# A change to a kernel

A Trainium2 kernel in raw Bass for eight cores. Each change is traced through the code before it is run; then its result is given, and at the end why.

## The inputs

From the reference program:

~~~python
kernel_name = 'mk_prb_d1_jaxref_2048_6b2b9b'
def setup_inputs(seed: int = 0):
    np.random.seed(seed)
    _w = jnp.asarray
    def _L0_attn_setup():
        import jax, jax.numpy as jnp
        import numpy as np
        B, S, DM = (2, 2048, 2048)
        H, KVH, HD = (16, 4, 128)
        REP = H // KVH
        ROPE_BASE = 10000.0
        EPS = 1e-06
        def _rope_tables(seq_len, dim):
            inv_freq = 1.0 / ROPE_BASE ** (jnp.arange(0, dim, 2, dtype=jnp.float32) / dim)
            t = jnp.arange(seq_len, dtype=jnp.float32)
            freqs = jnp.outer(t, inv_freq)
            emb = jnp.concatenate([freqs, freqs], -1)
            return (jnp.cos(emb), jnp.sin(emb))
        def _rotate_half(x):
            d = x.shape[-1] // 2
            return jnp.concatenate([-x[..., d:], x[..., :d]], axis=-1)
        key = jax.random.key(seed)
        k0, k1, k2, k3, k4 = jax.random.split(key, 5)
        w = lambda k, o, i: jax.random.normal(k, (o, i), jnp.float32) * (1.0 / np.sqrt(i))
        return {'x': jax.random.normal(k0, (B, S, DM), jnp.float32), 'Wq': w(k1, H * HD, DM), 'Wk': w(k2, KVH * HD, DM), 'Wv': w(k3, KVH * HD, DM), 'Wo': w(k4, DM, H * HD)}
    _L0_attn_in = _L0_attn_setup()
    def _L0_ffn_setup():
        import jax, jax.numpy as jnp
        import numpy as np
        E = 8
        TOP_K = 2
        H = 2048
        I = 1408
        SI = 5632
        key = jax.random.key(seed)
        ks = jax.random.split(key, 9)
        s = lambda fan_in: 1.0 / np.sqrt(fan_in)
        return {'hidden_states': jax.random.normal(ks[0], (4, 2048, H), dtype=jnp.float32), 'router_w': jax.random.normal(ks[1], (E, H), dtype=jnp.float32) * s(H), 'w_gate': jax.random.normal(ks[2], (E, H, I), dtype=jnp.float32) * s(H), 'w_up': jax.random.normal(ks[3], (E, H, I), dtype=jnp.float32) * s(H), 'w_down': jax.random.normal(ks[4], (E, I, H), dtype=jnp.float32) * s(I), 'sw_gate': jax.random.normal(ks[5], (H, SI), dtype=jnp.float32) * s(H), 'sw_up': jax.random.normal(ks[6], (H, SI), dtype=jnp.float32) * s(H), 'sw_down': jax.random.normal(ks[7], (SI, H), dtype=jnp.float32) * s(SI), 'shared_gate_w': jax.random.normal(ks[8], (H,), dtype=jnp.float32) * s(H)}
    _L0_ffn_in = _L0_ffn_setup()
    _d = {
        "L0_attn_x": _L0_attn_in["x"],
        "L0_attn_Wq": _L0_attn_in["Wq"],
        "L0_attn_Wk": _L0_attn_in["Wk"],
        "L0_attn_Wv": _L0_attn_in["Wv"],
        "L0_attn_Wo": _L0_attn_in["Wo"],
        "L0_ffn_router_w": _L0_ffn_in["router_w"],
        "L0_ffn_w_gate": _L0_ffn_in["w_gate"],
        "L0_ffn_w_up": _L0_ffn_in["w_up"],
        "L0_ffn_w_down": _L0_ffn_in["w_down"],
        "L0_ffn_sw_gate": _L0_ffn_in["sw_gate"],
        "L0_ffn_sw_up": _L0_ffn_in["sw_up"],
        "L0_ffn_sw_down": _L0_ffn_in["sw_down"],
        "L0_ffn_shared_gate_w": _L0_ffn_in["shared_gate_w"],
    }
    _x0 = _d["L0_attn_x"]
    _d["L0_attn_x"] = jax.random.normal(jax.random.fold_in(jax.random.key(seed), 1), (4, 2048, 2048), dtype=_x0.dtype)
    del _x0
    return _d
~~~

## The kernel

This version passes the check below. Parts that the changes do not touch are left out, as marked.

~~~python
import contextlib
import numpy as np
import concourse.bass as bass
import concourse.mybir as mybir
from concourse.bass_utils import run_bass_kernel_spmd
F32 = mybir.dt.float32
BF16 = mybir.dt.bfloat16
I32 = mybir.dt.int32
AF = mybir.ActivationFunctionType
ALU = mybir.AluOpType
AX = mybir.AxisListType
B, S, DM = 4, 2048, 2048
H, KVH, HD = 16, 4, 128
NT = 1024
TCH = NT // 128
ICH = DM // 128
NE, IFF, SI = 8, 1408, 5632
IFCH = IFF // 128
NUNIT = 12
LN_EPS = 1e-5
ATT_EPS = 1e-6
ROPE_BASE = 10000.0
N_PK, N_Q, N_K = 2 * KVH, 2 * H, 2 * KVH
ROPE_LAG = 3
VM = 384
NFULL = 2 * NT // VM
def visit_sizes():
    sizes = [VM] * NFULL
    j = NFULL
    while True:
        worst = max([min(VM - 1, (2 * NT - VM * full) // (j - full + 1))
                     for full in range(NFULL + 1) if 1 <= j - full + 1 <= NE])
        if worst <= 0:
            return sizes
        sizes.append((worst + 7) // 8 * 8)
        j += 1
        if j - NFULL + 1 > NE:
            return sizes
VSIZE = visit_sizes()
NV = len(VSIZE)
VSUB = [(n + 127) // 128 for n in VSIZE]
VROW = [128 * sum(VSUB[:j]) for j in range(NV + 1)]
NSLOT = VROW[NV]
NU = SI // IFF
PIECE = 2048
THIRD = [(0, 4), (4, 8), (8, 11)]
NRING = 11
RATE = 0.325
def make_schedule():
    routed = [("rx", 0, s) for s in range(VSUB[0])]
    for j in range(NV):
        routed += [("rg", j, i) for i in range(IFCH)]
        for ft in range(4):
            routed.append(("rd", j, ft))
            if j + 1 < NV and ft < VSUB[j + 1]:
                routed.append(("rx", j + 1, ft))
    shared = []
    for u in range(NU):
        shared += [("sg", u, i) for i in range(IFCH)] + [("sd", u, ft) for ft in range(4)]
    def cost(step):
        kind, a, _ = step
        if kind == "rx":
            return 2.0, 0.0
        if kind == "rg":
            return 32 * max(VSIZE[a] / 2.25, 60.0) / 1000, 2.1
        if kind == "rd":
            return VSUB[a] * IFCH * 0.228, 2.88
        return (14.6, 2.1) if kind == "sg" else (20.1, 2.88)
    order, took, moved = [], 0.0, 0.0
    ri = si = 0
    while ri < len(routed):
        us, mb = cost(routed[ri])
        if (si and moved + mb <= RATE * 1000 * (took + us) / 1000 + 6.0) or si >= len(shared) - 9:
            order.append(routed[ri])
            ri += 1
        else:
            us, mb = cost(shared[si])
            order.append(shared[si])
            si += 1
        took += us
        moved += mb
    ct = 0
    while si < len(shared):
        if shared[si] == ("sd", NU - 1, 0):
            order += [("cb", c, 0) for c in range(ct, TCH)]
            ct = TCH
        order.append(shared[si])
        si += 1
        for _ in range(2):
            if ct < TCH:
                order.append(("cb", ct, 0))
                ct += 1
    return order
SCHED = make_schedule()
STEP_GROUPS = [{"rx": 2, "rg": 2, "rd": VSUB[a] if k == "rd" else 0, "sg": 4, "sd": 4, "cb": 0}[k] for k, a, _ in SCHED]
STEP_PIECES = [{"rx": 0, "rg": 2, "rd": 3, "sg": 2, "sd": 3, "cb": 0}[k] for k, _, _ in SCHED]
GROUP0 = [sum(STEP_GROUPS[:n]) for n in range(len(SCHED) + 1)]
PIECE0 = [sum(STEP_PIECES[:n]) for n in range(len(SCHED) + 1)]
PIECE_READ = []
for _n, (_k, _a, _b) in enumerate(SCHED):
    _g = GROUP0[_n]
    if _k == "rg":
# ... lines 103 to 105 left out
    elif _k in ("rd", "sd"):
        PIECE_READ += [GROUP0[_n + 1]] * 3
LAST_ROUTED = max(n for n, s in enumerate(SCHED) if s[0] == "rd")
C_E8, C_LT, C_CE7, C_JV, C_RW, C_EI, C_CT = 0, 8, 72, 80, 80 + NV, 80 + 2 * NV, 88 + 2 * NV
N_CONST = 88 + 2 * NV + 34
def build_program():
    nc = bass.Bass("TRN2", target_bir_lowering=False, dynamic_dma_scratch_size=4096)
    d_x = nc.dram_tensor("x_main", [NT, DM], F32, kind="ExternalInput")
    d_xp = nc.dram_tensor("x_prefix", [NT, DM], F32, kind="ExternalInput")
    d_wq = nc.dram_tensor("wq_oc", [H * 128, DM], F32, kind="ExternalInput")
    d_wk = nc.dram_tensor("wk_oc", [KVH * 128, DM], F32, kind="ExternalInput")
    d_wv = nc.dram_tensor("wv_p", [128, ICH * 512], F32, kind="ExternalInput")
    d_wo = nc.dram_tensor("wo_fq", [4 * 128, 16 * 512], F32, kind="ExternalInput")
    d_rtT = nc.dram_tensor("rtT", [128, ICH * NE], F32, kind="ExternalInput")
    d_wgu = nc.dram_tensor("w_gate_up", [NE * IFCH * 2 * 128, PIECE], F32, kind="ExternalInput")
    d_wda = nc.dram_tensor("w_down_a", [NE * 4 * 2 * 128, PIECE], F32, kind="ExternalInput")
    d_wdb = nc.dram_tensor("w_down_b", [NE * 4 * 128, 1536], F32, kind="ExternalInput")
    d_swgu = nc.dram_tensor("sw_gate_up", [NU * IFCH * 2 * 128, PIECE], F32, kind="ExternalInput")
    d_swda = nc.dram_tensor("sw_down_a", [NU * 4 * 2 * 128, PIECE], F32, kind="ExternalInput")
    d_swdb = nc.dram_tensor("sw_down_b", [NU * 4 * 128, 1536], F32, kind="ExternalInput")
    d_sgT = nc.dram_tensor("sgT", [128, ICH], F32, kind="ExternalInput")
    d_cos = nc.dram_tensor("cosT", [128, NT], F32, kind="ExternalInput")
    d_sin = nc.dram_tensor("sinT", [128, NT], F32, kind="ExternalInput")
    d_cosp = nc.dram_tensor("cosTp", [128, NT], F32, kind="ExternalInput")
    d_sinp = nc.dram_tensor("sinTp", [128, NT], F32, kind="ExternalInput")
    d_mask = nc.dram_tensor("maskJI", [128, 128], F32, kind="ExternalInput")
    d_id32 = nc.dram_tensor("id32", [128, 128], F32, kind="ExternalInput")
    d_rmat = nc.dram_tensor("rmat", [128, 128], F32, kind="ExternalInput")
    d_tri = nc.dram_tensor("tri", [128, 128], F32, kind="ExternalInput")
    d_const = nc.dram_tensor("route_const", [128, N_CONST], F32, kind="ExternalInput")
    d_pmask = nc.dram_tensor("pmask", [128, 1], F32, kind="ExternalInput")
    d_out = nc.dram_tensor("out", [NT, DM], F32, kind="ExternalOutput")
    d_xn = nc.dram_tensor("xn_rows", [NT, DM], BF16, kind="Internal")
    d_xg = nc.dram_tensor("x_slots", [NSLOT, DM], BF16, kind="Internal")
    d_y = nc.dram_tensor("y_slots", [NSLOT, DM], F32, kind="Internal")
    OA = nc.alloc_sbuf_tensor("OA", [128, TCH * DM], F32)
    XN = nc.alloc_sbuf_tensor("XN", [128, ICH * NT], BF16)
    A1 = nc.alloc_sbuf_tensor("A1", [128, 16 * NT], BF16)
    KV = nc.alloc_sbuf_tensor("KV", [128, KVH * NT + TCH * KVH * 129], BF16)
    KV32 = KV.bitcast(F32)
    KTOK = nc.alloc_sbuf_tensor("KTOK", [128, KVH * 128], BF16)
    STS = nc.alloc_sbuf_tensor("STS", [128, KVH * 129], BF16)
    STS32 = nc.alloc_sbuf_tensor("STS32", [128, KVH * 129], F32)
    U = nc.alloc_sbuf_tensor("U", [128, 5632], F32)
    UB = U.bitcast(BF16)
    U32I = U.bitcast(I32)
    WA = nc.alloc_sbuf_tensor("WA", [128, 12288], BF16)
    WA32 = WA.bitcast(F32)
    GS = nc.alloc_sbuf_tensor("GS", [128, 2 * 512], F32)
    GSB = GS.bitcast(BF16)
    MASK = nc.alloc_sbuf_tensor("MASK", [128, 128], F32)
    ID32 = nc.alloc_sbuf_tensor("ID32", [128, 128], F32)
    IDB = nc.alloc_sbuf_tensor("IDB", [128, 128], BF16)
    RMAT = nc.alloc_sbuf_tensor("RMAT", [128, 128], BF16)
    PMASK = nc.alloc_sbuf_tensor("PMASK", [128, 1], F32)
    RT32 = nc.alloc_sbuf_tensor("RT32", [128, ICH * NE], F32)
    SGT = nc.alloc_sbuf_tensor("SGT", [128, ICH], BF16)
    YST = nc.alloc_sbuf_tensor("YST", [128, 4 * 512], F32)
    YSTB = YST.bitcast(BF16)
    GSR = nc.alloc_sbuf_tensor("GSR", [128, 2 * VM], F32)
    TRI = nc.alloc_sbuf_tensor("TRI", [128, 128], BF16)
    ONES = nc.alloc_sbuf_tensor("ONES", [128, 128], BF16)
    RC = nc.alloc_sbuf_tensor("RC", [128, N_CONST], F32)
    MSK = nc.alloc_sbuf_tensor("MSK", [128, TCH * NE], BF16)
    SLOT = nc.alloc_sbuf_tensor("SLOT", [128, 2 * TCH], I32)
    SIG = nc.alloc_sbuf_tensor("SIG", [128, TCH], F32)
    AM = nc.alloc_sbuf_tensor("AM", [128, 2 * 128], BF16)
    STAT = nc.alloc_sbuf_tensor("STAT", [128, 16 * 8], F32)
    T2 = nc.alloc_sbuf_tensor("T2", [128, 32], F32)
    DEN = nc.alloc_sbuf_tensor("DEN", [128, 16], F32)
    LG = nc.alloc_sbuf_tensor("LG", [128, TCH * NE], F32)
    TOP = nc.alloc_sbuf_tensor("TOP", [128, 256], F32)
    TRASH = nc.alloc_sbuf_tensor("TRASH", [128, 2048], BF16)
    CSB = TRASH
    PS = [nc.alloc_psum_tensor("ps%d" % i, [128, 512], F32) for i in range(7)]
    PT = nc.alloc_psum_tensor("pt", [128, 1024], BF16)
    def oa(ct, lo=0, hi=DM):
        return OA[:, ct * DM + lo:ct * DM + hi]
    def xslot(k):
        return WA32[:, (k % 3) * 2048:(k % 3 + 1) * 2048]
    def uslot(k, lo=0, hi=2048):
        return U[:, (k % 2) * 2048 + lo:(k % 2) * 2048 + hi]
    def lnT(t, ct, q):
        return bass.AP(t, (q * 4) * NT + ct * 128, [[t.shape[1], 128], [NT, 4], [1, 128]])
    A1_32 = A1.bitcast(F32)
    def kf(lo, hi):
        return KV[:, lo:hi]
    def vt(lo, hi):
        return KV[:, KVH * NT + lo:KVH * NT + hi]
    HR0 = IFCH * NT
    IDX0 = 5120
    def piece(n, width=PIECE):
        k = n % NRING
        return UB[:, k * PIECE:k * PIECE + width] if k < 5 else WA[:, (k - 5) * PIECE:(k - 5) * PIECE + width]
    def xrow(n):
        return TRASH[:, :] if n % 2 == 0 else KV[:, 6144:8192]
    STG = UB[:, 8192:10240]
    def yrow(k):
        return KV32[:, 0:2048] if k == 0 else A1_32[:, HR0 // 2:HR0 // 2 + 2048]
    def rope_item(n):
        if n < N_PK:
            oc, tt, t, kind = n // 2, n % 2, KV, "pk"
        elif n < N_PK + N_Q:
            oc, tt, t, kind = (n - N_PK) // 2, n % 2, A1, "q"
        else:
            oc, tt, t, kind = (n - N_PK - N_Q) // 2, n % 2, KV, "k"
        return kind, oc, tt, t[:, oc * NT + tt * 512:oc * NT + tt * 512 + 512]
    def head(h, c):
        return A1[:, h * NT + c * 128:h * NT + c * 128 + 128]
    def g3(t, col):
        return bass.AP(t, col, [[t.shape[1], 128], [NE, TCH], [1, NE]])
    def gbc(t, col):
        return bass.AP(t, col, [[t.shape[1], 128], [1, TCH], [0, NE]])
    def ev_v(qc, main, q):
        return 6 * qc + (3 + q if main else 1 + q // 2)
    def ev_a(qc, main, q):
        return 6 * qc + (3 + q if main else 1 + q // 2)
    def bc(t, col, s1, n1, s2, n2):
        return bass.AP(t, col, [[t.shape[1], 128], [s1, n1], [s2, n2]])
    NUM_BANK = [1, 4, 2, 3]
    RBANK = [0, 1, 4]
    PAIRS = [[2, 3], [5, 6]]
    st = contextlib.ExitStack()
    with st:
        def sem(name):
            return st.enter_context(nc.semaphore(name))
# ... lines 232 to 234 left out
        s_init = sem("state_zeroed")
# ... lines 236 to 249 left out
        s_ktp, s_ktev = sem("k_transposed"), sem("k_tok_evicted")
        s_smm, s_sacc = sem("state_mm"), sem("state_added")
        s_stcp = sem("state_copied")
# ... lines 253 to 262 left out
        s_piece = [sem("piece%d_loaded" % i) for i in range(NRING)]
        s_grp = sem("ffn_groups_mm")
        s_sil, s_h, s_dev = sem("silu_done"), sem("h_done"), sem("down_added")
        s_xrow = [sem("x_row%d_loaded" % i) for i in range(2)]
        s_xe, s_rsil, s_rh, s_yev = sem("x_evicted"), sem("r_silu_done"), sem("r_h_done"), sem("y_evicted")
        s_yst = [sem("y_store%d_done" % i) for i in range(4)]
        s_yg, s_cb = [sem("y_gather%d_done" % i) for i in range(2)], sem("combined")
        s_out = sem("stored")
        WO_IN = []
        for c in range(1, TCH, 2):
            for fq in (0, 1):
                for ct in (c - 1, c):
                    WO_IN.append((fq, ct))
        def prog_tensor(t):
# ... lines 277 to 308 left out
            def project(n, w_no, src):
                _, oc, tt, _ = rope_item(n)
                base = (w_no % 2) * 2048
                t.wait_ge(s_pw[w_no % 2], 16 * (w_no // 2 + 1))
                if n >= 4:
                    t.wait_ge(s_pev, n - 3)
                for ic in range(ICH):
                    ins = t.matmul(PS[n % 4][:, :], WA[:, base + ic * 128:base + (ic + 1) * 128],
                                   src[:, ic * NT + tt * 512:ic * NT + tt * 512 + 512],
                                   start=(ic == 0), stop=(ic == ICH - 1))
                ins.then_inc(s_pmm, 1)
            def rotate(n):
                t.wait_ge(s_pev, n + 1)
                if n >= 2:
                    t.wait_ge(s_rotev, n - 1)
                t.matmul(PS[4 + n % 2][:, :], RMAT[:, :], rope_item(n)[3],
                         start=True, stop=True).then_inc(s_rot, 1)
            def v_project(first, src):
                t.wait_ge(s_vw, 16)
                for ct in range(TCH):
                    if ct >= 2:
                        t.wait_ge(s_vev, first + ct - 1)
                    for ic in range(ICH):
                        ins = t.matmul(PS[ct % 2][:, :], src[:, ic * NT + ct * 128:ic * NT + ct * 128 + 128],
                                       WA[:, 4096 + ic * 512:4096 + (ic + 1) * 512],
                                       start=(ic == 0), stop=(ic == ICH - 1))
                    ins.then_inc(s_vmm, 1)
            def state(k, c):
                for g in range(KVH):
                    ins = t.transpose(PT[:, g * 128:(g + 1) * 128], kf(g * NT + c * 128, g * NT + c * 128 + 128),
                                      IDB[:, :])
                ins.then_inc(s_ktp, 1)
                t.wait_ge(s_ktev, k + 1)
                for g in range(KVH):
                    if k:
                        t.wait_ge(s_sacc, 4 * (k - 1) + g + 1)
                    t.matmul(PS[NUM_BANK[g]][:, 0:129], KTOK[:, g * 128:(g + 1) * 128],
                             vt(c * KVH * 129 + g * 129, c * KVH * 129 + (g + 1) * 129),
                             start=True, stop=True).then_inc(s_smm, 1)
# ... lines 348 to 360 left out
            for c in range(TCH):
                if c:
                    t.wait_ge(s_ktev, c)
                state(c, c)
            t.wait_ge(s_sacc, 4 * TCH)
# ... lines 366 to 388 left out
            def wo_in(w):
                fq, ct = WO_IN[w]
                t.wait_ge(s_wow[fq], 64)
                t.wait_ge(s_fev_v, ct + 1)
                t.wait_ge(s_fev_a, ct + 1)
                if w:
                    t.wait_ge(s_woev, w)
                wt = UB if fq == 0 else WA
                for cc in range(16):
                    ins = t.matmul(PS[5][:, :], head(cc, ct), wt[:, cc * 512:(cc + 1) * 512],
                                   start=(cc == 0), stop=(cc == 15))
                ins.then_inc(s_wo, 1)
# ... lines 401 to 403 left out
            def scores(c, h):
                n = c * H + h
                if n >= 2:
                    t.wait_ge(s_am, n - 1)
                t.matmul(PS[0 if h % 2 == 0 else 6][:, 0:128],
                         kf((h // KVH) * NT + c * 128, (h // KVH) * NT + c * 128 + 128),
                         head(h, c), start=True, stop=True).then_inc(s_ab, 1)
# ... lines 411 to 460 left out
            def loaded(n):
                t.wait_ge(s_piece[n % NRING], 16 * (n // NRING + 1))
            def routed_x(xs, sub, n):
                t.wait_ge(s_xrow[xs % 2], 16 * (xs // 2 + 1))
                for hh in range(2):
                    if xs or hh:
                        t.wait_ge(s_xe, 2 * xs + hh)
                    for k in range(8):
                        ic = hh * 8 + k
                        ins = t.transpose(PT[:, k * 128:(k + 1) * 128], xrow(xs)[:, ic * 128:(ic + 1) * 128],
                                          IDB[:, :])
                    ins.then_inc(s_grp, 1)
            def routed_gate_up(j, i, n, p):
                k, nt = j * IFCH + i, VSIZE[j]
                if i == 0:
                    t.wait_ge(s_xe, 2 * sum(VSUB[:j + 1]))
                    if j:
                        t.wait_ge(s_yev, 4 * sum(VSUB[:j]))
                loaded(p)
                if k >= 2:
# ... lines 481 to 494 left out
            def routed_down(j, ft, n, p):
                t.wait_ge(s_rh, IFCH * (j + 1))
                for k in range(3):
                    loaded(p + k)
# ... lines 499 to 525 left out
            def shared_down(u, ft, n, p):
                if ft == 0:
                    t.wait_ge(s_h, 2 * IFCH * (u + 1))
                for k in range(3):
                    loaded(p + k)
# ... lines 531 to 554 left out
                elif kind == "sd":
                    shared_down(a, b, n, p)
        def prog_vector(v):
            v.memset(bass.AP(KV, KVH * NT + 128, [[KV.shape[1], 128], [129, TCH * KVH], [1, 1]]), 1.0)
            v.memset(ONES[:, :], 1.0)
            v.memset(YST[:, :], 0.0).then_inc(s_zt, 1)
            v.memset(STS32[:, :], 0.0).then_inc(s_init, 1)
            def variance(idx):
                s0 = idx * 8
                v.tensor_scalar(STAT[:, s0 + 2:s0 + 3], STAT[:, s0:s0 + 1], 1.0 / DM, None, ALU.mult)
                v.tensor_scalar(STAT[:, s0 + 4:s0 + 5], STAT[:, s0 + 1:s0 + 2], 1.0 / DM, None, ALU.mult)
                v.drain()
                v.tensor_tensor(STAT[:, s0 + 3:s0 + 4], STAT[:, s0 + 2:s0 + 3], STAT[:, s0 + 2:s0 + 3], ALU.mult)
                v.drain()
                v.tensor_tensor(STAT[:, s0 + 4:s0 + 5], STAT[:, s0 + 4:s0 + 5], STAT[:, s0 + 3:s0 + 4], ALU.subtract)
                v.drain()
                v.tensor_scalar(STAT[:, s0 + 4:s0 + 5], STAT[:, s0 + 4:s0 + 5], LN_EPS, None,
                                ALU.add).then_inc(s_var, 1)
            def normalize(qc, main):
                s0 = ((TCH if main else 0) + qc) * 8
                v.wait_ge(s_rstd, 2 * qc + main + 1)
                if main and qc:
                    v.wait_ge(s_rmm, qc)
                src = oa(qc) if main else xslot(qc)
                dst = uslot(qc) if main else xslot(qc)
                v.tensor_scalar(dst, src, STAT[:, s0 + 2:s0 + 3], STAT[:, s0 + 6:s0 + 7],
                                ALU.subtract, ALU.mult).then_inc(s_xn, 1)
            for pc in range(TCH + 2):
                if pc >= 2:
                    qc = pc - 2
                    normalize(qc, 0)
                    for q in (0, 2):
                        v.wait_ge(s_tp, 8 * qc + q + 1)
                        v.tensor_copy(lnT(A1, qc, q), PS[q % 2][:, 0:512]).then_inc(s_ev_v, 1)
                    normalize(qc, 1)
                    for q in range(4):
# ... lines 591 to 601 left out
                if pc < TCH:
                    v.wait_ge(s_xm[pc], 16)
                    v.reduce_sum(STAT[:, (TCH + pc) * 8:(TCH + pc) * 8 + 1], oa(pc), axis=AX.X).then_inc(s_sum_v, 1)
                if 1 <= pc <= TCH:
                    v.wait_ge(s_sq, 2 * pc - 1)
# ... lines 607 to 612 left out
            def first_of(eq, eq_col):
                v.tensor_tensor(T1, eq, bc(RC, C_E8, 0, TCH, 1, NE), ALU.mult)
                v.drain()
                v.reduce_max(T2[:, 16:24], g3(TOP, 192), axis=AX.X)
                v.drain()
                v.tensor_tensor(eq, T1, gbc(T2, 16), ALU.is_equal)
                v.drain()
# ... lines 620 to 633 left out
            v.tensor_tensor(MSK[:, :], EQ1, EQ2, ALU.add).then_inc(s_cmb, 1)
            v.tensor_tensor(T2[:, 16:24], T2[:, 8:16], T2[:, 0:8], ALU.subtract).then_inc(s_d2, 1)
            v.wait_ge(s_e2, 1)
            v.tensor_scalar(T2[:, 16:24], T2[:, 24:32], 1.0, None, ALU.add)
# ... lines 638 to 641 left out
            def assign_slots():
                R_N, R_Q, R_QM, R_R, R_B, R_QT, R_RV, R_START = 0, 8, 16, 24, 32, 40, 48, 56
                R_DA, R_DB, R_EV, R_BQ, R_P, R_T, R_S = 64, 72, 80, 96, 112, 192, 320
                def row8(col):
                    return YST[:, col:col + NE]
# ... lines 647 to 714 left out
            def rope(n):
                kind, oc, tt, d = rope_item(n)
                v.wait_ge(s_csm if kind != "pk" else s_csp, 32)
                v.wait_ge(s_pev, n + 1)
                if n:
# ... lines 720 to 726 left out
                v.drain()
                v.tensor_scalar(GSB[:, 512:1024], GSB[:, 0:512], 0.0, None, ALU.min).then_inc(s_rmin, 1)
                v.drain()
                v.tensor_scalar(GSB[:, 0:512], GSB[:, 0:512], 0.0, None, ALU.max)
                v.wait_ge(s_rexp, n + 1)
                v.drain()
                if kind == "pk":
                    v.tensor_tensor(GSB[:, 0:512], GSB[:, 0:512], GSB[:, 512:1024], ALU.add)
                    v.drain()
                    v.tensor_scalar(d, GSB[:, 0:512], PMASK[:, 0:1], None, ALU.mult).then_inc(s_rfin, 1)
                else:
                    v.tensor_tensor(d, GSB[:, 0:512], GSB[:, 512:1024], ALU.add).then_inc(s_rfin, 1)
            def v_evict(first):
                for ct in range(TCH):
                    v.wait_ge(s_vmm, first + ct + 1)
                    v.tensor_copy(bass.AP(KV, KVH * NT + ct * KVH * 129, [[KV.shape[1], 128], [129, KVH], [1, 128]]),
                                  PS[ct % 2][:, :]).then_inc(s_vev, 1)
            def state_add(k):
                for g in range(KVH):
                    v.wait_ge(s_smm, 4 * k + g + 1)
                    v.tensor_tensor(STS32[:, g * 129:(g + 1) * 129], STS32[:, g * 129:(g + 1) * 129],
                                    PS[NUM_BANK[g]][:, 0:129], ALU.add).then_inc(s_sacc, 1)
# ... lines 749 to 758 left out
            def wo_add(w):
                fq, ct = WO_IN[w]
                v.wait_ge(s_wo, w + 1)
                v.tensor_tensor(oa(ct, fq * 512, (fq + 1) * 512), oa(ct, fq * 512, (fq + 1) * 512),
                                PS[5][:, :], ALU.add).then_inc(s_woev, 1)
            def mask(c, h):
                n = c * H + h
                v.wait_ge(s_ab, n + 1)
                if n >= 2:
                    v.wait_ge(s_num, n - 1)
                v.tensor_tensor(AM[:, (h % 2) * 128:(h % 2) * 128 + 128],
                                PS[0 if h % 2 == 0 else 6][:, 0:128], MASK[:, :], ALU.mult).then_inc(s_am, 1)
            for c in range(TCH):
                mask(c, 0)
# ... lines 773 to 789 left out
                v.tensor_copy(bass.AP(A1, c * 128, [[A1.shape[1], 128], [NT, 8], [1, 128]]),
                              PT[:, :]).then_inc(s_fev_v, 1)
            for w in range(12, 16):
                wo_add(w)
# ... lines 794 to 801 left out
            def routed_x(xs, j, sub, g):
                cols = min(128, VSIZE[j] - sub * 128)
                for hh in range(2):
                    v.wait_ge(s_grp, g + hh + 1)
                    v.tensor_copy(bass.AP(KV, hh * 8 * VM + sub * 128, [[KV.shape[1], 128], [VM, 8], [1, cols]]),
                                  bass.AP(PT, 0, [[PT.shape[1], 128], [128, 8], [1, cols]])).then_inc(s_xe, 1)
            def routed_h(j, i, g):
                k, nt = j * IFCH + i, VSIZE[j]
                v.wait_ge(s_rsil, k + 1)
                v.wait_ge(s_grp, g + 2)
                v.tensor_tensor(A1[:, HR0 + i * VM:HR0 + i * VM + nt], GSR[:, (k % 2) * VM:(k % 2) * VM + nt],
                                PS[RBANK[(2 * k + 1) % 3]][:, 0:nt], ALU.mult).then_inc(s_rh, 1)
            def shared_h(u, i, g):
                for tt in range(2):
                    k = 2 * (u * IFCH + i) + tt
                    v.wait_ge(s_sil, k + 1)
                    v.wait_ge(s_grp, g + 2 * tt + 2)
                    v.tensor_tensor(A1[:, i * NT + tt * 512:i * NT + tt * 512 + 512],
                                    GS[:, (k % 2) * 512:(k % 2 + 1) * 512],
                                    PS[PAIRS[k % 2][1]][:, :], ALU.mult).then_inc(s_h, 1)
            def shared_add(u, ft, g):
                for ctg in range(4):
                    q = 4 * (4 * u + ft) + ctg
                    v.wait_ge(s_grp, g + ctg + 1)
                    for k in range(2):
                        ct = 2 * ctg + k
                        o = oa(ct, ft * 512, (ft + 1) * 512)
                        v.scalar_tensor_tensor(o, PS[PAIRS[q % 2][k]][:, :], SIG[:, ct:ct + 1], o,
                                               ALU.mult, ALU.add).then_inc(s_dev, 1)
            def combine(ct):
                for k in range(2):
                    v.wait_ge(s_yg[k], 16 * (ct + 1))
                    v.drain()
                    v.scalar_tensor_tensor(oa(ct), yrow(k), T2[:, 16 + 8 * k + ct:17 + 8 * k + ct], oa(ct),
                                           ALU.mult, ALU.add).then_inc(s_cb, 1)
            xs = 0
            for n, (kind, a, b) in enumerate(SCHED):
                g = GROUP0[n]
                if kind == "rx":
                    routed_x(xs, a, b, g)
# ... lines 842 to 850 left out
        def prog_scalar(s):
            def load_prefix(pc):
                if pc >= 3:
                    s.wait_ge(s_tp, 8 * (pc - 3) + 4)
                s.dma_start(xslot(pc), d_xp[pc * 128:(pc + 1) * 128, :]).then_inc(s_xp[pc % 3], 16)
            def rstd(idx, k):
                s0 = idx * 8
                s.wait_ge(s_var, k + 1)
                s.activation(STAT[:, s0 + 7:s0 + 8], STAT[:, s0 + 4:s0 + 5], AF.Ln)
                s.drain()
                s.activation(STAT[:, s0 + 6:s0 + 7], STAT[:, s0 + 7:s0 + 8], AF.Exp,
                             scale=-0.5).then_inc(s_rstd, 1)
            load_prefix(0)
            load_prefix(1)
            for pc in range(TCH + 2):
                if pc >= 2:
                    qc = pc - 2
                    for q in (1, 3):
                        s.wait_ge(s_tp, 8 * qc + q + 1)
                        s.copy(lnT(A1, qc, q), PS[q % 2][:, 0:512]).then_inc(s_ev_a, 1)
                    for q in range(4):
                        s.wait_ge(s_tp, 8 * qc + 4 + q + 1)
                        if q % 2 == 0:
                            if qc and q == 0:
                                s.wait_ge(s_xd[(qc - 1) % 2], 16 * ((qc + 1) // 2))
                            s.wait_ge(s_ev_v, ev_v(qc, 1, q))
                            s.copy(uslot(qc + 1, q * 512, (q + 1) * 512), PS[q % 2][:, 0:512]).then_inc(s_ev_a, 1)
                        else:
                            s.copy(lnT(XN, qc, q), PS[q % 2][:, 0:512]).then_inc(s_ev_a, 1)
                if 1 <= pc and pc + 1 < TCH:
                    load_prefix(pc + 1)
# ... lines 882 to 897 left out
            s.wait_ge(s_d2, 1)
            s.activation(T2[:, 24:32], T2[:, 16:24], AF.Exp).then_inc(s_e2, 1)
            def evict(n):
                s.wait_ge(s_pmm, n + 1)
                s.copy(rope_item(n)[3], PS[n % 4][:, :]).then_inc(s_pev, 1)
            def rope(n):
                s.wait_ge(s_rot, n + 1)
                if n:
                    s.wait_ge(s_sin, n)
                s.copy(GSB[:, 1024:1536], PS[4 + n % 2][:, :]).then_inc(s_rotev, 1)
                s.wait_ge(s_rmin, n + 1)
                s.activation(GSB[:, 512:1024], GSB[:, 512:1024], AF.Exp).then_inc(s_rexp, 1)
            def project(lo, hi):
                for n in range(lo, hi):
                    evict(n)
                    if n - lo >= ROPE_LAG:
                        rope(n - ROPE_LAG)
                for n in range(hi - ROPE_LAG, hi):
                    rope(n)
            def k_tok(k):
                s.wait_ge(s_ktp, k + 1)
                if k:
                    s.wait_ge(s_smm, 4 * k)
                s.copy(KTOK[:, :], PT[:, 0:KVH * 128]).then_inc(s_ktev, 1)
            project(0, N_PK)
            for c in range(TCH):
                k_tok(c)
            project(N_PK, N_PK + N_Q)
            project(N_PK + N_Q, N_PK + N_Q + N_K)
            s.wait_ge(s_init, 1)
            for c in range(TCH):
                s.wait_ge(s_sacc, 4 * (TCH + c))
                if c:
                    s.wait_ge(s_num, H * c)
                s.copy(STS[:, :], STS32[:, :]).then_inc(s_stcp, 1)
                for h in range(H):
                    j = h % 4
                    if j == 0:
                        s.wait_ge(s_den, c * 4 + h // 4 + 1)
                    s.activation(head(h, c), PS[NUM_BANK[j]][:, 0:128], AF.Copy,
                                 scale=DEN[:, 4 + j:5 + j]).then_inc(s_oev, 1)
                k_tok(TCH + c)
                s.wait_ge(s_flip, 2 * c + 2)
                s.copy(bass.AP(A1, 8 * NT + c * 128, [[A1.shape[1], 128], [NT, 8], [1, 128]]),
                       PT[:, :]).then_inc(s_fev_a, 1)
            for ct in range(TCH):
                s.wait_ge(s_gmm, ct + 1)
                s.activation(SIG[:, ct:ct + 1], PS[4][:, 0:1], AF.Sigmoid).then_inc(s_sig, 1)
            def routed_silu(j, i, g):
                k, nt = j * IFCH + i, VSIZE[j]
                s.wait_ge(s_grp, g + 1)
                if k >= 2:
                    s.wait_ge(s_rh, k - 1)
                s.activation(GSR[:, (k % 2) * VM:(k % 2) * VM + nt], PS[RBANK[(2 * k) % 3]][:, 0:nt],
                             AF.Silu).then_inc(s_rsil, 1)
            def shared_silu(u, i, g):
                for tt in range(2):
                    k = 2 * (u * IFCH + i) + tt
                    s.wait_ge(s_grp, g + 2 * tt + 1)
                    if k >= 2:
                        s.wait_ge(s_h, k - 1)
                    s.activation(GS[:, (k % 2) * 512:(k % 2 + 1) * 512], PS[PAIRS[k % 2][0]][:, :],
                                 AF.Silu).then_inc(s_sil, 1)
            def routed_y(j, ft, g):
                for sub in range(VSUB[j]):
                    dq = 4 * sum(VSUB[:j]) + ft * VSUB[j] + sub
                    s.wait_ge(s_grp, g + sub + 1)
                    if dq >= 4:
                        s.wait_ge(s_yst[dq % 4], 16 * (dq // 4))
                    s.copy(YST[:, (dq % 4) * 512:(dq % 4 + 1) * 512], PS[RBANK[dq % 3]][:, :]).then_inc(s_yev, 1)
            for n, (kind, a, b) in enumerate(SCHED):
                g = GROUP0[n]
# ... lines 970 to 975 left out
        def prog_gpsimd(g):
            g.dma_start(IDB[:, :], d_id32.ap()).then_inc(s_cbf, 16)
            g.dma_start(RMAT[:, :], d_rmat.ap()).then_inc(s_cbf, 16)
            g.dma_start(SGT[:, :], d_sgT.ap()).then_inc(s_cbf, 16)
            g.dma_start(TRI[:, :], d_tri.ap()).then_inc(s_cbf, 16)
            def store_rows(qc):
                g.wait_ge(s_xn, 2 * qc + 2)
                g.dma_start(d_xn[qc * 128:(qc + 1) * 128, :], uslot(qc)).then_inc(s_xd[qc % 2], 16)
            def load_proj(w_no, src, oc):
                base = (w_no % 2) * 2048
                if w_no >= 2:
                    g.wait_ge(s_pmm, 2 * (w_no - 1))
                g.dma_start(WA[:, base:base + 2048], src[oc * 128:(oc + 1) * 128, :]).then_inc(s_pw[w_no % 2], 16)
            for qc in range(5):
                store_rows(qc)
            g.wait_ge(s_sq, 2 * TCH)
            g.dma_start(CSB[:, 0:NT], d_cosp.ap()).then_inc(s_csp, 16)
            g.dma_start(CSB[:, NT:2 * NT], d_sinp.ap()).then_inc(s_csp, 16)
            for qc in range(5, TCH - 1):
                store_rows(qc)
            g.wait_ge(s_tp, 8 * (TCH - 1) + 4)
            for oc in range(2):
                load_proj(oc, d_wk, oc)
            g.dma_start(WA[:, 4096:4096 + ICH * 512], d_wv.ap()).then_inc(s_vw, 16)
            store_rows(TCH - 1)
            for oc in range(2, KVH):
                load_proj(oc, d_wk, oc)
            g.wait_ge(s_rfin, N_PK)
            g.dma_start(CSB[:, 0:NT], d_cos.ap()).then_inc(s_csm, 16)
            g.dma_start(CSB[:, NT:2 * NT], d_sin.ap()).then_inc(s_csm, 16)
            def scatter_rows(ct):
                g.wait_ge(s_stg, 16 * (ct + 1))
                for k in range(2):
                    g.indirect_dma_start(
                        d_xg.ap(), bass.IndirectOffsetOnAxis(ap=SLOT[:, 8 * k + ct:8 * k + ct + 1], axis=0),
                        STG, None).then_inc(s_scat, 16)
            for oc in range(H):
                load_proj(KVH + oc, d_wq, oc)
# ... lines 1014 to 1020 left out
            def load_wo(fq):
                wt = UB if fq % 2 == 0 else WA
                for qq in range(4):
                    g.dma_start(wt[:, qq * 2048:(qq + 1) * 2048],
                                d_wo[fq * 128:(fq + 1) * 128, qq * 2048:(qq + 1) * 2048]).then_inc(s_wow[fq % 2], 16)
# ... lines 1026 to 1032 left out
            def slot_free(n):
                if n >= NRING:
                    g.wait_ge(s_grp, PIECE_READ[n - NRING])
                else:
                    g.wait_ge(s_wo, 20 if n < 5 else 24)
            def gather_piece(n, src, j, c, width=PIECE):
                slot_free(n)
                col = IDX0 + j * 34 + c
                g.indirect_dma_start(piece(n, width), None, src.ap(),
                                     bass.IndirectOffsetOnAxis(ap=U32I[:, col:col + 1], axis=0)
                                     ).then_inc(s_piece[n % NRING], 16)
            def load_piece(n, src, row, width=PIECE):
                slot_free(n)
                g.dma_start(piece(n, width), src[row * 128:(row + 1) * 128, :]).then_inc(s_piece[n % NRING], 16)
            def gather_y(ct):
                if ct == 0:
                    g.wait_ge(s_grp, GROUP0[LAST_ROUTED + 1])
                    for k in range(4):
                        g.wait_ge(s_yst[k], 16 * ((4 * sum(VSUB) - k + 3) // 4))
                for k in range(2):
                    if ct:
                        g.wait_ge(s_cb, 2 * (ct - 1) + k + 1)
                    g.indirect_dma_start(yrow(k), None, d_y.ap(),
                                         bass.IndirectOffsetOnAxis(ap=SLOT[:, 8 * k + ct:8 * k + ct + 1], axis=0)
                                         ).then_inc(s_yg[k], 16)
            for n, (kind, a, b) in enumerate(SCHED):
                p = PIECE0[n]
                if kind == "rg":
                    gather_piece(p, d_wgu, a, 2 * b)
                    gather_piece(p + 1, d_wgu, a, 2 * b + 1)
                elif kind == "rd":
# ... lines 1064 to 1067 left out
                    load_piece(p, d_swgu, (a * IFCH + b) * 2)
                    load_piece(p + 1, d_swgu, (a * IFCH + b) * 2 + 1)
                elif kind == "sd":
                    load_piece(p, d_swda, (a * 4 + b) * 2)
                    load_piece(p + 1, d_swda, (a * 4 + b) * 2 + 1)
                    load_piece(p + 2, d_swdb, a * 4 + b, 1536)
                elif kind == "cb":
                    gather_y(a)
        def prog_sync(sy):
            sy.dma_start(MASK[:, :], d_mask.ap()).then_inc(s_c32, 16)
            sy.dma_start(ID32[:, :], d_id32.ap()).then_inc(s_c32, 16)
            sy.dma_start(PMASK[:, :], d_pmask.ap()).then_inc(s_c32, 16)
            sy.dma_start(RT32[:, :], d_rtT.ap()).then_inc(s_c32, 16)
            sy.dma_start(RC[:, :], d_const.ap()).then_inc(s_c32, 16)
            for ct in range(TCH):
                sy.dma_start(oa(ct), d_x[ct * 128:(ct + 1) * 128, :]).then_inc(s_xm[ct], 16)
            sy.wait_ge(s_zt, 1)
            sy.dma_start(d_xg.ap().rearrange("(k p) f -> p k f", p=128),
                         bass.AP(YSTB, 0, [[YSTB.shape[1], 128], [0, NSLOT // 128], [1, DM]])).then_inc(s_zero, 16)
            for k in range(2):
                sy.wait_ge(s_xd[k], 16 * TCH // 2)
            sy.wait_ge(s_rmm, TCH)
            for ct in range(TCH):
                if ct:
                    sy.wait_ge(s_scat, 32 * ct)
                sy.dma_start(STG, d_xn[ct * 128:(ct + 1) * 128, :]).then_inc(s_stg, 16)
            X_ROW = [VROW[j] + 128 * k for j in range(NV) for k in range(VSUB[j])]
            def load_x(xs):
                sy.dma_start(xrow(xs), d_xg[X_ROW[xs]:X_ROW[xs] + 128, :]).then_inc(s_xrow[xs % 2], 16)
            def store_y(j, ft):
                for sub in range(VSUB[j]):
                    dq = 4 * sum(VSUB[:j]) + ft * VSUB[j] + sub
                    row = VROW[j] + 128 * sub
                    sy.wait_ge(s_yev, dq + 1)
                    sy.dma_start(d_y[row:row + 128, ft * 512:(ft + 1) * 512],
                                 YST[:, (dq % 4) * 512:(dq % 4 + 1) * 512]).then_inc(s_yst[dq % 4], 16)
            def store_out(ft):
                for ct in range(TCH):
                    if ft == 0:
                        sy.wait_ge(s_cb, 2 * ct + 2)
                    sy.wait_ge(s_dev, 8 * (4 * (NU - 1) + ft) + ct + 1)
                    sy.dma_start(d_out[ct * 128:(ct + 1) * 128, ft * 512:(ft + 1) * 512],
                                 oa(ct, ft * 512, (ft + 1) * 512)).then_inc(s_out, 16)
            sy.wait_ge(s_scat, 32 * TCH)
            sy.wait_ge(s_rfin, N_PK + N_Q + N_K)
            load_x(0)
            sy.wait_ge(s_sacc, 8 * TCH)
            sy.wait_ge(s_num, H * TCH)
            load_x(1)
            xs = 0
            for n, (kind, a, b) in enumerate(SCHED):
                if kind == "rx":
                    if xs + 2 < len(X_ROW):
                        sy.wait_ge(s_grp, GROUP0[n] + 2)
                        load_x(xs + 2)
                    xs += 1
                elif kind == "rd":
                    store_y(a, b)
                elif kind == "sd" and a == NU - 1:
                    store_out(b)
            sy.wait_ge(s_out, 16 * 4 * TCH)
# ... lines 1129 to 1136 left out
def _get_nc():
    if "nc" not in _cached:
        _cached["nc"] = build_program()
    return _cached["nc"]
def _rope_tables():
    inv_freq = 1.0 / ROPE_BASE ** (np.arange(0, HD, 2, dtype=np.float32) / HD)
    t = np.arange(S, dtype=np.float32)
    freqs = np.outer(t, inv_freq).astype(np.float32)
    emb = np.concatenate([freqs, freqs], -1)
    return np.cos(emb).astype(np.float32), np.sin(emb).astype(np.float32)
def make_in_maps(inputs):
# ... lines 1148 to 1159 left out
    sg = np.asarray(inputs["L0_ffn_shared_gate_w"], dtype=np.float32)
# ... lines 1161 to 1164 left out
    def gate_up(gate, up):
        both = np.stack([gate, up], axis=1)
        n = both.shape[0]
        both = both.reshape(n, 2, ICH, 128, IFCH, 128).transpose(0, 4, 1, 3, 2, 5)
        return np.ascontiguousarray(both).reshape(n * IFCH * 2 * 128, PIECE)
    def down(w):
        n = w.shape[0]
        w = w.reshape(n, IFCH, 128, 4, 512)
        first = np.ascontiguousarray(w[:, 0:8].reshape(n, 2, 4, 128, 4, 512).transpose(0, 4, 1, 3, 2, 5))
        rest = np.ascontiguousarray(w[:, 8:11].transpose(0, 3, 2, 1, 4))
        return first.reshape(n * 4 * 2 * 128, PIECE), rest.reshape(n * 4 * 128, 1536)
# ... lines 1176 to 1197 left out
    route_const = np.concatenate([np.tile(route_row, (128, 1)), j[:, None] + piece_rows[None, :]],
# ... lines 1199 to 1218 left out
def kernel(**inputs):
    nc = _get_nc()
    in_maps = make_in_maps(inputs)
    res = run_bass_kernel_spmd(nc, in_maps, core_ids=list(range(8)))
    out = np.empty((B, S, DM), dtype=np.float32)
    for core in range(8):
        b = core // 2
        hh = core % 2
        out[b, hh * NT:(hh + 1) * NT, :] = res.results[core]["out"]
    return out
~~~

## The check

Each version is built for the chip and then run in the instruction-level simulator with its race detector on. The run must end, and the outputs must be finite and agree with the reference within bounds. A version can fail by a data race, a semaphore race, a deadlock, NaN or inf, wrong values, a read of memory that it has not written, or a refusal by the build. The simulator fills memory that was never written with NaN and refuses most reads of bytes that still belong to an earlier tile.

## Change 1, to the kernel above

~~~diff
--- before.py
+++ after.py
@@ -22,7 +22,7 @@
 ROPE_BASE = 10000.0
 N_PK, N_Q, N_K = 2 * KVH, 2 * H, 2 * KVH
 ROPE_LAG = 3
-VM = 384
+VM = 512
 NFULL = 2 * NT // VM
 def visit_sizes():
     sizes = [VM] * NFULL
@@ -46,6 +46,8 @@
 THIRD = [(0, 4), (4, 8), (8, 11)]
 NRING = 11
 RATE = 0.325
+AHEAD = 8.0
+TAIL = 13
 def make_schedule():
     routed = [("rx", 0, s) for s in range(VSUB[0])]
     for j in range(NV):
@@ -68,32 +70,33 @@
         return (14.6, 2.1) if kind == "sg" else (20.1, 2.88)
     order, took, moved = [], 0.0, 0.0
     ri = si = 0
+    after_down = False
     while ri < len(routed):
         us, mb = cost(routed[ri])
-        if (si and moved + mb <= RATE * 1000 * (took + us) / 1000 + 6.0) or si >= len(shared) - 9:
-            order.append(routed[ri])
-            ri += 1
-        else:
+        late = moved + mb > RATE * 1000 * (took + us) / 1000 + AHEAD
+        if si < len(shared) - TAIL and (si == 0 or late or (after_down and routed[ri][0] != "rx")):
             us, mb = cost(shared[si])
             order.append(shared[si])
             si += 1
+            after_down = False
+        else:
+            after_down = routed[ri][0] == "rd" or (after_down and routed[ri][0] == "rx")
+            order.append(routed[ri])
+            ri += 1
         took += us
         moved += mb
-    ct = 0
-    while si < len(shared):
-        if shared[si] == ("sd", NU - 1, 0):
-            order += [("cb", c, 0) for c in range(ct, TCH)]
-            ct = TCH
-        order.append(shared[si])
-        si += 1
-        for _ in range(2):
-            if ct < TCH:
-                order.append(("cb", ct, 0))
-                ct += 1
-    return order
+    for ct in range(TCH + 2):
+        if ct < TCH:
+            order.append(("cg", ct, 0))
+        if ct >= 1:
+            order.append(shared[si])
+            si += 1
+        if ct >= 2:
+            order.append(("cb", ct - 2, 0))
+    return order + shared[si:]
 SCHED = make_schedule()
-STEP_GROUPS = [{"rx": 2, "rg": 2, "rd": VSUB[a] if k == "rd" else 0, "sg": 4, "sd": 4, "cb": 0}[k] for k, a, _ in SCHED]
-STEP_PIECES = [{"rx": 0, "rg": 2, "rd": 3, "sg": 2, "sd": 3, "cb": 0}[k] for k, _, _ in SCHED]
+STEP_GROUPS = [{"rx": 2, "rg": 2, "rd": VSUB[a] if k == "rd" else 0, "sg": 4, "sd": 4, "cg": 0, "cb": 0}[k] for k, a, _ in SCHED]
+STEP_PIECES = [{"rx": 0, "rg": 2, "rd": 3, "sg": 2, "sd": 3, "cg": 0, "cb": 0}[k] for k, _, _ in SCHED]
 GROUP0 = [sum(STEP_GROUPS[:n]) for n in range(len(SCHED) + 1)]
 PIECE0 = [sum(STEP_PIECES[:n]) for n in range(len(SCHED) + 1)]
 PIECE_READ = []
@@ -109,7 +112,7 @@
 C_E8, C_LT, C_CE7, C_JV, C_RW, C_EI, C_CT = 0, 8, 72, 80, 80 + NV, 80 + 2 * NV, 88 + 2 * NV
 N_CONST = 88 + 2 * NV + 34
 def build_program():
-    nc = bass.Bass("TRN2", target_bir_lowering=False, dynamic_dma_scratch_size=4096)
+    nc = bass.Bass("TRN2", target_bir_lowering=False, dynamic_dma_scratch_size=2048)
     d_x = nc.dram_tensor("x_main", [NT, DM], F32, kind="ExternalInput")
     d_xp = nc.dram_tensor("x_prefix", [NT, DM], F32, kind="ExternalInput")
     d_wq = nc.dram_tensor("wq_oc", [H * 128, DM], F32, kind="ExternalInput")
@@ -140,12 +143,12 @@
     d_y = nc.dram_tensor("y_slots", [NSLOT, DM], F32, kind="Internal")
     OA = nc.alloc_sbuf_tensor("OA", [128, TCH * DM], F32)
     XN = nc.alloc_sbuf_tensor("XN", [128, ICH * NT], BF16)
-    A1 = nc.alloc_sbuf_tensor("A1", [128, 16 * NT], BF16)
+    A1 = nc.alloc_sbuf_tensor("A1", [128, IFCH * NT + IFCH * VM], BF16)
     KV = nc.alloc_sbuf_tensor("KV", [128, KVH * NT + TCH * KVH * 129], BF16)
     KV32 = KV.bitcast(F32)
-    KTOK = nc.alloc_sbuf_tensor("KTOK", [128, KVH * 128], BF16)
-    STS = nc.alloc_sbuf_tensor("STS", [128, KVH * 129], BF16)
-    STS32 = nc.alloc_sbuf_tensor("STS32", [128, KVH * 129], F32)
+    ST = nc.alloc_sbuf_tensor("ST", [128, KVH * 128 + 3 * KVH * 129], BF16)
+    KTOK, STS = ST[:, 0:KVH * 128], ST[:, KVH * 128:KVH * 257]
+    STS32 = ST.bitcast(F32)[:, KVH * 257 // 2:KVH * 257 // 2 + KVH * 129]
     U = nc.alloc_sbuf_tensor("U", [128, 5632], F32)
     UB = U.bitcast(BF16)
     U32I = U.bitcast(I32)
@@ -198,10 +201,10 @@
         k = n % NRING
         return UB[:, k * PIECE:k * PIECE + width] if k < 5 else WA[:, (k - 5) * PIECE:(k - 5) * PIECE + width]
     def xrow(n):
-        return TRASH[:, :] if n % 2 == 0 else KV[:, 6144:8192]
+        return TRASH[:, :] if n % 2 == 0 else ST[:, 0:2048]
     STG = UB[:, 8192:10240]
     def yrow(k):
-        return KV32[:, 0:2048] if k == 0 else A1_32[:, HR0 // 2:HR0 // 2 + 2048]
+        return (KV32[:, 0:2048], KV32[:, 2048:4096], A1_32[:, HR0 // 2:HR0 // 2 + 2048], YST[:, :])[k]
     def rope_item(n):
         if n < N_PK:
             oc, tt, t, kind = n // 2, n % 2, KV, "pk"
@@ -266,7 +269,7 @@
         s_xrow = [sem("x_row%d_loaded" % i) for i in range(2)]
         s_xe, s_rsil, s_rh, s_yev = sem("x_evicted"), sem("r_silu_done"), sem("r_h_done"), sem("y_evicted")
         s_yst = [sem("y_store%d_done" % i) for i in range(4)]
-        s_yg, s_cb = [sem("y_gather%d_done" % i) for i in range(2)], sem("combined")
+        s_yg, s_cb = [sem("y_gather%d_done" % i) for i in range(4)], sem("combined")
         s_out = sem("stored")
         WO_IN = []
         for c in range(1, TCH, 2):
@@ -558,7 +561,7 @@
             v.memset(bass.AP(KV, KVH * NT + 128, [[KV.shape[1], 128], [129, TCH * KVH], [1, 1]]), 1.0)
             v.memset(ONES[:, :], 1.0)
             v.memset(YST[:, :], 0.0).then_inc(s_zt, 1)
-            v.memset(STS32[:, :], 0.0).then_inc(s_init, 1)
+            v.memset(STS32, 0.0).then_inc(s_init, 1)
             def variance(idx):
                 s0 = idx * 8
                 v.tensor_scalar(STAT[:, s0 + 2:s0 + 3], STAT[:, s0:s0 + 1], 1.0 / DM, None, ALU.mult)
@@ -830,9 +833,10 @@
                                                ALU.mult, ALU.add).then_inc(s_dev, 1)
             def combine(ct):
                 for k in range(2):
-                    v.wait_ge(s_yg[k], 16 * (ct + 1))
+                    b = 2 * (ct % 2) + k
+                    v.wait_ge(s_yg[b], 16 * (ct // 2 + 1))
                     v.drain()
-                    v.scalar_tensor_tensor(oa(ct), yrow(k), T2[:, 16 + 8 * k + ct:17 + 8 * k + ct], oa(ct),
+                    v.scalar_tensor_tensor(oa(ct), yrow(b), T2[:, 16 + 8 * k + ct:17 + 8 * k + ct], oa(ct),
                                            ALU.mult, ALU.add).then_inc(s_cb, 1)
             xs = 0
             for n, (kind, a, b) in enumerate(SCHED):
@@ -918,7 +922,7 @@
                 s.wait_ge(s_ktp, k + 1)
                 if k:
                     s.wait_ge(s_smm, 4 * k)
-                s.copy(KTOK[:, :], PT[:, 0:KVH * 128]).then_inc(s_ktev, 1)
+                s.copy(KTOK, PT[:, 0:KVH * 128]).then_inc(s_ktev, 1)
             project(0, N_PK)
             for c in range(TCH):
                 k_tok(c)
@@ -929,7 +933,7 @@
                 s.wait_ge(s_sacc, 4 * (TCH + c))
                 if c:
                     s.wait_ge(s_num, H * c)
-                s.copy(STS[:, :], STS32[:, :]).then_inc(s_stcp, 1)
+                s.copy(STS, STS32).then_inc(s_stcp, 1)
                 for h in range(H):
                     j = h % 4
                     if j == 0:
@@ -1049,12 +1053,12 @@
                     g.wait_ge(s_grp, GROUP0[LAST_ROUTED + 1])
                     for k in range(4):
                         g.wait_ge(s_yst[k], 16 * ((4 * sum(VSUB) - k + 3) // 4))
+                if ct >= 2:
+                    g.wait_ge(s_cb, 2 * (ct - 1))
                 for k in range(2):
-                    if ct:
-                        g.wait_ge(s_cb, 2 * (ct - 1) + k + 1)
-                    g.indirect_dma_start(yrow(k), None, d_y.ap(),
+                    g.indirect_dma_start(yrow(2 * (ct % 2) + k), None, d_y.ap(),
                                          bass.IndirectOffsetOnAxis(ap=SLOT[:, 8 * k + ct:8 * k + ct + 1], axis=0)
-                                         ).then_inc(s_yg[k], 16)
+                                         ).then_inc(s_yg[2 * (ct % 2) + k], 16)
             for n, (kind, a, b) in enumerate(SCHED):
                 p = PIECE0[n]
                 if kind == "rg":
@@ -1071,7 +1075,7 @@
                     load_piece(p, d_swda, (a * 4 + b) * 2)
                     load_piece(p + 1, d_swda, (a * 4 + b) * 2 + 1)
                     load_piece(p + 2, d_swdb, a * 4 + b, 1536)
-                elif kind == "cb":
+                elif kind == "cg":
                     gather_y(a)
         def prog_sync(sy):
             sy.dma_start(MASK[:, :], d_mask.ap()).then_inc(s_c32, 16)
~~~

### Trace

1. The hunks, in order.
 - `VM` 384 to 512: visit sizes, slot counts, `KV`, `GSR` and HR strides.
 - `AHEAD`, `TAIL`, a new `make_schedule` loop and a new tail that emits `cg`, a shared step, then `cb`.
 - `STEP_GROUPS`/`STEP_PIECES` gain `cg`, with 0 groups and 0 pieces.
 - DMA scratch 4096 to 2048.
 - `A1` resized; `KTOK`, `STS`, `STS32` become views of one tensor `ST`.
 - `xrow` odd moves from `KV` to `ST`; `yrow` gets four buffers; `s_yg` gets four semaphores.
 - Operand spellings for `STS32`, `KTOK`, `STS`.
 - `combine` and `gather_y` use buffer `2*(ct%2)+k`; the `s_cb` wait in `gather_y` changes; Pool dispatches `gather_y` at `cg`.

2. Visit sizes. `NFULL` = 2048//512 = 4. j=4 gives 2048//5 = 409, rounded to 416; then 344, 296, 256, 192, 128, 64; at j=11 `worst` is 0 and the list returns. NV = 11 (13 before). `VSUB` is 4 five times, then 3, 3, 2, 2, 1, 1: a sum of 32, so NSLOT = 4096. Index columns reach 5120 + 11*34 = 5494, below 5632. A routed group of 512 fp32 fills exactly one 2 KiB bank, which the Trainium skill's PSUM page allows. The uses inside `assign_slots` and `routed_gate_up` are left out.

3. Buffer extents. `routed_x` writes `KV` up to 8*512 + 7*512 + 512 = 8192 columns, and `KV` has 4096 + 4128 = 8224. `A1` becomes 11264 + 5632 = 16896 columns, at least 16*NT = 16384 for the heads; the printed patterns take `A1.shape[1]` as row step. `GSR` holds 2*512. `ST` has 512 + 1548 = 2060 columns: `KTOK` 0–512, `STS` 512–1028, and `STS32` fp32 514–1030, which is bf16 1028–2060. The views do not overlap.

4. Space, in bytes per partition, new total. OA 65536, XN 32768, A1 33792, KV 16448, ST 4120, U 22528, WA 24576, GS 4096, YST 8192, GSR 4096, TRASH 4096: 220248. MASK, ID32, IDB, RMAT 1536; PMASK, RT32, SGT 548; TRI, ONES 512; RC 144*4 = 576; MSK through TOP 2720. The sum is 226140, plus 2048 of scratch is 228188, under 229376. The passing version comes to 228204 by the same count, so this one is 16 smaller.

5. Does the smaller scratch matter? A 128-row Pool DMA takes about 9 descriptors per side per engine. How the ring behaves when nearly full is not shown; nothing printed condemns it.

6. `xrow(1)` now covers `KTOK`, `STS` and most of `STS32`. `load_x(1)` sits behind `sy.wait_ge(s_sacc, 8 * TCH)` (64, the last state addition, after the last use of `KTOK`) and `sy.wait_ge(s_num, H * TCH)` (128). The `STS` copy itself uses `s_num` as its release of earlier readers, `s.wait_ge(s_num, H * c)`, so 128 stands for the last `STS` reads. Those two waits cover the new placement.

7. `yrow` buffers: `KV32` 0–2048 and 2048–4096, `A1_32` 5632–7680, and `YST`. The first gather waits for `GROUP0[LAST_ROUTED + 1]`, after every routed matmul reading `KV` and the HR region, and for each `s_yst[k]` at 16*32 (128 stores in total, 32 each). Shared hidden rows stay below column 11264. Reuse of a buffer is guarded by `s_cb`, and each `s_yg[b]` has one gather in flight.

8. The schedule tail. `shared` has 4*15 = 60 steps; the loop stops taking them at si = 47. The tail takes nine, so at the latest it uses 47 to 55 and leaves the four `sd` of the last unit. All `cb` therefore precede `("sd", 3, 0)`. The neighbour pair `combine(7)` then `shared_add` starts on `oa(0)`; `oa(7)` is touched only seven operations later.

9. Next, the tail by hand, with shared steps A, B, C and so on.
 - ct=0: `cg0`.
 - ct=1: `cg1`, A.
 - ct=2: `cg2`, B, `cb0`.
 - ct=3: `cg3`, C, `cb1`.
 - ct=9: shared, `cb7`.
 Pool, VectorE and TensorE walk this same list; the Pool loop `for n, (kind, a, b) in enumerate(SCHED)` issues a step's pieces at that step, without lookahead.

10. Could `cg2` wait on something that comes after it? `gather_y(2)` runs `if ct >= 2: g.wait_ge(s_cb, 2 * (ct - 1))`, which is `s_cb >= 2`. Only `combine` increments `s_cb`, twice per ct, so 2 needs `combine(0)`, step `cb0`. That step follows B in the list.

11. Can VectorE reach `cb0` without B? Before it, VectorE must run B's `shared_h` (or `shared_add`), which waits on `s_grp` at `g + 2 * tt + 2`, a count TensorE reaches only after B's matmuls. Those need B's weight pieces: `loaded(n)` waits for `s_piece[n % NRING]` at 16*(n//NRING+1). `shared_gate_up` and part of the dispatch are left out, but `STEP_PIECES` gives `sg` two pieces and Pool issues them by `load_piece(p, d_swgu, ...)`. Pool reaches that `load_piece` only after `cg2`.

12. Could earlier pieces meet B's count? Piece numbers are issued in order, one increment of 16 each, and B's two have not been issued. Their ring slots stay one round short. The cycle is therefore closed: Pool at `cg2` waits for `combine(0)`; VectorE waits for B's groups; TensorE waits for B's pieces; Pool holds those pieces. In the passing version `gather_y(ct)` was issued at `cb` ct, waiting on `s_cb` from `combine(ct-1)`, which lay earlier in the list, so no such loop existed.

13. Does timing open it? No. The wait at ct=2 is unconditional, `s_cb` starts at zero and `combine` appears nowhere before `cb0`. `cg0` and `cg1` carry no `s_cb` wait, so the run gets past them and A completes.

14. Weighing. Space, extents and the reuse of `ST`, `KV`, `A1` and `YST` hold on the printed lines. The scratch size and the left-out parts stay open but are weaker than the cycle, which is met on every schedule once routed work ends. The forecast is that the run stops at Pool's `cg2` wait, with VectorE and TensorE stuck on step B: a deadlock.

Verdict before the run: it deadlocks (chance of passing: 4 in 100).

### Result

The version deadlocked.

~~~text
DeadlockException: Deadlock detected!
simulate(): machine quiescent with 5 timeline(s) still parked — deadlock:
  Core 0: DVE waits for ACT, ACT waits for PE, PE waits for PL, PL waits for DVE.
  Core 0: DVE is stuck at I-18062 (EventSemaphore, just before kernel.py:822): silu_done (Sem182) is 66 and must be >= 67. ACT I-20025 (Activation, kernel.py:963) would add 1, but comes 2 instructions after I-20023, where ACT is stuck; 21 more instructions would add to it.
  Core 0: ACT is stuck at I-20023 (EventSemaphore, just before kernel.py:963): ffn_groups_mm (Sem181) is 614 and must be >= 615. PE I-13838 (Matmult, kernel.py:525) would add 1, but comes 16 instructions after I-13822, where PE is stuck; 59 more instructions would add to it.
  Core 0: PE is stuck at I-13822 (EventSemaphore, just before kernel.py:525): piece3_loaded (Sem173) is 688 and must be >= 704. PL I-21571 (DMACopy, kernel.py:1050) would add 16, but comes 6 instructions after I-21565, where PL is stuck; 3 more instructions would add to it.
  Core 0: PL is stuck at I-21565 (EventSemaphore, just before kernel.py:1059): combined (Sem199) is 0 and must be >= 2. DVE I-18070 (TensorScalarPtr, kernel.py:839) would add 1, but comes 8 instructions after I-18062, where DVE is stuck; 15 more instructions would add to it.
  Core 0: SP is stuck at I-22020 (EventSemaphore, just before kernel.py:1113): combined (Sem199) is 0 and must be >= 2. DVE I-18070 (TensorScalarPtr, kernel.py:839) would add 1, but comes 8 instructions after I-18062, where DVE is stuck; 15 more instructions would add to it.
~~~

## Trying a fix

Steps 9 to 12 found this fault: PL at `kernel.py:1059` needs `combined` 2, while PE needs `piece3_loaded` 704 from a load behind that wait. The repair must put `cb` ct-2 and its preceding shared step before `cg` ct; reordering the tail keeps all four buffers.

~~~diff
--- before.py
+++ after.py
@@ -87,6 +87,4 @@
         moved += mb
     for ct in range(TCH + 2):
-        if ct < TCH:
-            order.append(("cg", ct, 0))
         if ct >= 1:
             order.append(shared[si])
@@ -94,4 +92,6 @@
         if ct >= 2:
             order.append(("cb", ct - 2, 0))
+        if ct < TCH:
+            order.append(("cg", ct, 0))
     return order + shared[si:]
 SCHED = make_schedule()
~~~

At `cg` ct, Pool has now issued every piece that VectorE's path to `combine(ct - 2)` needs, and that combine's gathers came two rounds earlier. The tail still takes nine shared steps, and `cg` has no groups or pieces, so counts and space are unchanged. The risk is a fault hidden behind the deadlock, in the buffer reuse or in left-out `assign_slots` lines under the new visit sizes; the printed waits cover the former. Chance of passing: 87 in 100.

The patched version passed the check.

The pass, not repeated on a chip, confirms the reordered tail and shows no fault behind the deadlock. The patch cures it. It gives up one shared step between `cg` and `cb` for ct 1 to 7: three before, two now. "The repair must put" is too strong: `cb` ct-2 and `cg` ct, both listed before shared step ct, would break the cycle too. The forecast left `assign_slots` open; its code is left out.

## Why change 1 failed

The rule is from the code: Pool issues both weight pieces and row gathers in `SCHED` order, so a gather must not wait on a combine that needs pieces listed after it. Before the change, `gather_y(ct)` waited only for combines listed ahead of it.

A chip would hang too: the wait is unconditional, and the Trainium skill's PSUM page calls the GpSimd queue strict FIFO.

The trace in hindsight. The forecast of the trace was right. Steps 10 to 12 decided it and hold; the message adds ScalarE between TensorE and VectorE.

Step 8 takes its own bound for the real split. "The loop stops taking them at si = 47" names only the cap: the tail starts at 44, since `silu_done` 66 makes A `("sd", 2, 3)` and B `("sg", 3, 0)`, so the nine steps are 44 to 52. "The neighbour pair `combine(7)` then `shared_add`" is therefore wrong; the next step is `("sg", 3, 8)`, a `shared_h`.

The sums in steps 2 to 4 recount correctly. Step 11 leaned on the left-out `shared_gate_up`, and PE's stop on that step's piece agrees with it. The scratch doubt of step 5 is settled for the simulator only: the patched version keeps 2048.

To carry over. When a gather is moved earlier in a step list that one queue shares with weight loads, check that each wait before it can be met using only loads listed ahead of it on that queue.
